# A change to a kernel

A Trainium2 kernel in raw Bass. Each change is traced through the code before it is run; then its result is given, and at the end why.

## The inputs

The reference program's inputs, by name, type and shape:

~~~text
x: float32 [8, 64, 256]
ctx_1024: float32 [8, 1024, 256]
mask_BxSxS2_ik1: int32 [8, 64, 1024]
L0_xattn_w_q: float32 [256, 256]
L0_xattn_w_k: float32 [256, 256]
L0_xattn_w_v: float32 [256, 256]
L0_xattn_w_o: float32 [256, 256]
L0_xattn_b_q: float32 [256]
L0_xattn_b_k: float32 [256]
L0_xattn_b_v: float32 [256]
L0_xattn_b_o: float32 [256]
L0_attn_log_dt: float32 [256, 1]
L0_attn_inv_w_real: float32 [256, 16]
L0_attn_w_imaginary: float32 [256, 16]
L0_attn_B: float32 [256, 16, 2]
L0_attn_P: float32 [1, 256, 16, 2]
L0_attn_C: float32 [256, 16, 2]
L0_attn_D: float32 [256]
L0_ffn_keys: float32 [16, 256]
L0_ffn_w1: float32 [16, 1024, 256]
L0_ffn_b1: float32 [16, 1024]
L0_ffn_w2: float32 [16, 256, 1024]
L0_ffn_b2: float32 [16, 256]
L0_ffn_rw: float32 [16, 256]
L0_ffn_rb: float32 [16]
L1_xattn_gamma: float32 [256]
L1_xattn_beta: float32 [256]
L1_attn_W_in: float32 [1024, 256]
L1_attn_W_out: float32 [256, 512]
L1_attn_W_sB: float32 [16, 512]
L1_attn_W_sC: float32 [16, 512]
L1_attn_W_sD1: float32 [128, 512]
L1_attn_W_sD2: float32 [512, 128]
L1_attn_conv_w: float32 [512, 1, 4]
L1_attn_conv_b: float32 [512]
L1_attn_A_param: float32 [512, 16]
L1_attn_D_param: float32 [512]
L1_ffn_gate_w: float32 [8, 256]
L1_ffn_wg: float32 [8, 128, 256]
L1_ffn_wu: float32 [8, 128, 256]
L1_ffn_wd: float32 [8, 256, 128]
L1_ffn_sg: float32 [128, 256]
L1_ffn_su: float32 [128, 256]
L1_ffn_sd: float32 [256, 128]
~~~

## The kernel

This version passes the check below. Parts that the changes do not touch are left out, as marked.

~~~python
from contextlib import ExitStack
import concourse.bass as bass
import numpy as np
from concourse import mybir
F32 = mybir.dt.float32
F32R = mybir.dt.float32r
I32 = mybir.dt.int32
ACT = mybir.ActivationFunctionType
ALU = mybir.AluOpType
AX = mybir.AxisListType
P = 128
B, S, D = 8, 64, 256
KEYS = 1024
TOK = B * S
TC = TOK // P
DC = D // P
# ... lines 17 to 22 left out
E0, TOP0, F0 = 16, 4, 1024
# ... lines 24 to 29 left out
EW = 2 * DC * F0
UNITS = FC
# ... lines 32 to 38 stand in the diff
LAYERS = 6
Q_BANKS, FIRST_BANKS = (2, 3, 5, 6), (4, 7)
KEYS_AT, VALUES_AT, NEXT_KEYS_AT = (0, 2), (1, 3, 5, 7), (4, 6)
EARLY = 2
# ... lines 43 to 51 stand in the diff
    at, out = 0, {}
    for name, width in widths:
# ... lines 54 to 56 left out
FIRST, FIRST_W = columns([("wq", DC * 2 * D), ("bq", STACKS), ("wk", DC * D), ("bk", DC), ("wv", DC * D)])
TABLE, TABLE_W = columns([
# ... lines 59 to 67 left out
ROWS, ROWS_W = columns([("bv", D), ("bo", D), ("gamma", D), ("beta", D), ("rb", E0)])
def part(tile, layout, name):
    a, b = layout[name]
    return tile[:, a:b]
class Order:
    def __init__(self, eng, sem):
        self.eng, self.sem, self.count = eng, sem, 0
    def mark(self, ins):
        self.count += 1
        ins.then_inc(self.sem, 1)
    def settle(self):
        self.eng.wait_ge(self.sem, self.count)
    def step(self, ins):
        self.mark(ins)
        self.settle()
def over(ap, n, axis):
    ap = ap.unsqueeze(axis)
    shape = list(ap.shape)
    shape[axis] = n
    return ap.broadcast_to(shape)
def build(nc, d, out):
    ctx = ExitStack()
    with ctx:
        names = set()
        def sem(name):
            assert name not in names
            names.add(name)
            return ctx.enter_context(nc.semaphore(name))
# ... lines 96 to 98 left out
        def sb(region, name, shape, dt=F32):
            width = int(np.prod(shape[1:])) * 4
            at = place[region]
            place[region] = at + -(-width // 64) * 64
            assert place[region] <= ends[region], (name, region, place[region] - ends[region])
            return nc.alloc_sbuf_tensor_at(name, shape, dt, offset=at)
        first = sb("common", "first", [P, FIRST_W])
        table = sb("common", "table", [P, TABLE_W])
        later = sb("common", "later", [P, LATER_W])
        rows = sb("common", "rows", [P, ROWS_W])
        b2 = sb("common", "b2", [E0, D])
        X = sb("common", "X", [P, TC, D])
        xn = sb("common", "xn", [P, TC, D])
        xnT = sb("common", "xnT", [P, DC, TOK])
        stats = sb("common", "stats", [P, TC, 6])
        moments = sb("common", "moments", [P, TC, 2])
        vareps = sb("common", "vareps", [P, TC])
        rstd = sb("common", "rstd", [P, TC])
        taps = sb("common", "taps", [P, B, DC])
        key_sum = sb("common", "key_sum", [P, DC, E0])
        key_sq = sb("common", "key_sq", [P, DC, E0])
        stat2 = sb("common", "stat2", [P, TC, 4])
        exp_a = sb("common", "exp_a", [P, CC * NSTATE])
        ident = part(table, TABLE, "ident")
        ones = part(table, TABLE, "ones")
# ... lines 124 to 129 left out
        top = place["phase"]
        ctx_raw = sb("phase", "ctx_raw", [P, DC, KEYS])
        w_kv = [[sb("phase", f"w_{n}_{part_of}", [P, DC, D], F32R) for part_of in ("hi", "lo")] for n in "kv"]
        k_stack = sb("phase", "k_stack", [P, STACKS, KEYS], F32R)
        V = sb("phase", "V", [P, KC, D])
        probs = [sb("phase", f"probs{k}", [P, KEYS]) for k in range(2)]
        probsT = [sb("phase", f"probsT{k}", [P, KC, PAIRS, P]) for k in range(DC)]
        q_part = [sb("phase", f"q_{n}", [P, STACKS, TOK], F32R) for n in ("hi", "lo")]
        q_stack = [sb("phase", f"q_stack_{n}", [P, STACKS, 4, S], F32R) for n in ("hi", "lo")]
        negmax_raw = [sb("phase", f"negmax_raw{k}", [P, 1]) for k in range(2)]
        negmax = [sb("phase", f"negmax{k}", [P, 1]) for k in range(2)]
        sums = [sb("phase", f"sums{k}", [P, PAIRS]) for k in range(DC)]
        inv_sums = [sb("phase", f"inv_sums{k}", [P, PAIRS]) for k in range(DC)]
        inv_diag = sb("phase", "inv_diag", [P, PAIRS, P])
        own = sb("phase", "own", [P, 2, S])
        attn = sb("phase", "attn", [P, DC, P])
        s4 = {n: sb("phase", "s4_" + n, [P, DC * NSTATE]) for n in ("wr", "wi", "ew")}
        s4v = sb("phase", "s4_v", [P, 7, DC * NSTATE])
        s4t = sb("phase", "s4_t", [P, DC * NSTATE])
        s4g = [sb("phase", f"s4_g{k}", [P, MODES, DC * NSTATE]) for k in range(6)]
        s4p = sb("phase", "s4_p", [P, 8, MODES * DC, NSTATE])
        s4s = sb("phase", "s4_s", [P, 14, MODES, DC])
        s4dt = sb("phase", "s4_dt", [P, DC])
        s4l = [sb("phase", f"s4_l{k}", [P, B, DC, MODES]) for k in range(2)]
        place["phase"] = top
        conv = [sb("phase", f"conv{k}", [P, DC, TOK]) for k in range(2)]
        raw = staged + [sb("phase", f"raw{k % WB}", [P, EW]) for k in range(3, WB + 1)]
        raw = raw[-1:] + raw[:-1]
        mid = [sb("phase", f"mid{k}", [P, P]) for k in range(HB)]
        xT = [sb("phase", f"xT{k}", [P, DC, P]) for k in range(2)]
# ... lines 160 to 166 stand in the diff
        nth = sb("phase", "nth", [P, TC, E0])
        chosen = sb("phase", "chosen", [P, TC, TOP0, E0])
        past = sb("phase", "past", [P, E0, TOP0 - 1])
        extra = sb("phase", "extra", [P, E0])
        extra_sum = sb("phase", "extra_sum", [P, E0])
        shift = sb("phase", "shift", [P, E0])
        shifted = sb("phase", "shifted", [P, TC, E0])
        slot = sb("phase", "slot", [P, TC, E0])
        slot_f = sb("phase", "slot_f", [P, TC, TOP0])
        ended = sb("phase", "ended", [1, OVER, E0])
        owner_f = sb("phase", "owner_f", [1, OVER])
        gate_of = sb("phase", "gate_of", [P, TC, TOP0, E0])
# ... lines 179 to 194 stand in the diff
        restart = sb("common", "restart", [P, TC, E0])
        earlier = sb("common", "earlier", [P, P + 1])
        slots = sb("common", "slots", [P, TC * TOP0], I32)
        owner = sb("common", "owner", [1, OVER], I32)
        gate_top = sb("common", "gate_top", [P, TC, TOP0])
        assert place["common"] <= base + FIRST_W * 4
        place["common"] = common_end
        x_slots = nc.dram_tensor("x_slots", (TILES * P, D), F32, kind="Internal").ap()
# ... lines 203 to 205 left out
        mask = [sb("phase", f"mask{k}", [P, KEYS], I32) for k in range(2)]
        ctxT2, ctxN2 = [], []
        for p in range(TC):
            ctxT2.append(sb("phase" if p else "stage", f"ctxT2{p}", [P, 2, DC, KEYS]))
            ctxN2.append(sb("phase" if p else "stage", f"ctxN2{p}", [P, 2, KC, D]))
        probs2 = [sb("phase", f"probs2{k}", [P, KEYS]) for k in range(2)]
        probsT2 = [sb("phase", "probsT20", [P, KC, P])]
        mask += [sb("phase", f"mask{p}", [P, KEYS], I32) for p in range(2, TC)]
        place["phase"] = top
        probsT2.append(sb("phase", "probsT21", [P, KC, P]))
        place["phase"] = top
        place["stage"] = base + STAGE_AT
        Bbc = sb("phase", "Bbc", [P, NSTATE, TOK])
        Cbc = sb("phase", "Cbc", [P, NSTATE, TOK])
        a_pad = sb("phase", "a_pad", [P, CC, B, S + KER - 1])
        aT = sb("phase", "aT", [P, CC, TOK])
        gT = sb("phase", "gT", [P, CC, TOK])
        delta = sb("phase", "delta", [P, CC, TOK])
        drive = sb("phase", "drive", [P, CC, TOK])
        conv_acc = sb("phase", "conv_acc", [P, CC, TOK])
        gated_sum = sb("phase", "gated_sum", [P, TOK])
# ... lines 227 to 232 left out
        wf = [sb("phase", f"wf{k}", [P, 3 * D]) for k in range(FB)]
        place["phase"] = top
        f_hi = [sb("phase", f"f_hi{k}", [P, 3 * D], F32R) for k in range(FB)]
        f_lo = [sb("phase", f"f_lo{k}", [P, 3 * D], F32R) for k in range(FB)]
        x1_hi = sb("phase", "x1_hi", [P, DC, TOK], F32R)
        x1_lo = sb("phase", "x1_lo", [P, DC, TOK], F32R)
        act_f = [sb("phase", f"act_f{k}", [P, TOK]) for k in range(FB)]
        hid_f = [sb("phase", f"hid_f{k}", [P, TOK]) for k in range(FB)]
        hid_hi = [sb("phase", f"hid_hi{k}", [P, TOK], F32R) for k in range(FB)]
        hid_lo = [sb("phase", f"hid_lo{k}", [P, TOK], F32R) for k in range(FB)]
        logits1 = sb("phase", "logits1", [P, TC, ROUTED1])
        above1 = sb("phase", "above1", [P, TC, ROUTED1, ROUTED1])
        tied1 = sb("phase", "tied1", [P, TC, ROUTED1, ROUTED1])
        rank1 = sb("phase", "rank1", [P, TC, ROUTED1])
        best1 = sb("phase", "best1", [P, TC])
        gate1 = sb("phase", "gate1", [P, TC, E1])
        banks = ctx.enter_context(nc.psum_tensor("banks", [P, 8, 512], F32))
        def pb(i):
            return banks[:, i, :] if isinstance(i, int) else banks[:, bass.ds(i, 1), :].rearrange("p a n -> p (a n)")
# ... lines 252 to 257 left out
        dve_step, pool_step = sem("dve_step"), sem("pool_step")
        stats_ready, moments_ready, var_ready, rstd_ready, xn_ready = (
            sem(n) for n in ("stats_ready", "moments_ready", "var_ready", "rstd_ready", "xn_ready"))
        pair_var_ready, pair_rstd_ready = sem("pair_var_ready"), sem("pair_rstd_ready")
        xt_done, xt0_ready, xt1_ready = sem("xt_done"), sem("xt0_ready"), sem("xt1_ready")
# ... lines 263 to 271 left out
        out_done, x_updated = sem("out_done"), sem("x_updated")
# ... lines 273 to 275 left out
        zeroed, sel_ready, counted, slots_ready, scattered = (
            sem(n) for n in ("zeroed", "sel_ready", "counted", "slots_ready", "scattered"))
        rows_turned, xT_ready, y_taken = (sem(n) for n in ("rows_turned", "xT_ready", "y_taken"))
        rows_loaded = [sem(f"rows_loaded{k}") for k in range(len(X_PIECES) - 1)]
        y_stored = [sem(f"y_stored{k}") for k in range(YB)]
        gathered = [sem(f"gathered{t}") for t in range(TC)]
        keys_ready, logits_done, ssq_ready = sem("keys_ready"), sem("logits_done"), sem("ssq_ready")
        centred, gate_exp, gate_ready = sem("centred"), sem("gate_exp"), sem("gate_ready")
# ... lines 284 to 291 left out
        early_turned, early_ready = sem("early_turned"), sem("early_ready")
# ... lines 293 to 317 left out
        def norm_of(k, t):
            return TC * (k - 1) + t + 1
        def piece_at(b, step, last=False):
# ... lines 321 to 323 left out
        def _(sp):
# ... lines 325 to 334 left out
            def expert(i):
                if i < E0:
                    of = d["w0"][i]
                else:
                    if i == E0:
                        sp.wait_ge(slots_ready, 2)
                    e = sp.value_load(owner[0:1, i - E0:i - E0 + 1], min_val=0, max_val=E0 - 1)
                    of = d["w0"][bass.ds(e, 1)].rearrange("a p n -> p (a n)")
                sp.dma_start(raw[i % WB][:], of).then_inc(raw_loaded[i % WB], 16)
# ... lines 344 to 349 left out
            for k, pieces in enumerate((piece_at(B - 2, VALUES_AT[-1]), 8 * B)):
                sp.wait_ge(proj_done, pieces)
                expert(k + 1)
            sp.wait_ge(x_updated, 1)
            sp.wait_ge(pads_ready, 1)
            sp.dma_start(x_slots.rearrange("(p a) n -> p (a n)", p=P).rearrange("p (k n) -> p k n", k=8), over(zero[:], 8, 1))\
                .then_inc(zeroed, 16)
            sp.wait_ge(taps_ready, 1)
            for i in (0, 3, 4):
                expert(i)
            sp.wait_ge(x_updated, 2)
            for m in range(TC):
# ... lines 362 to 368 stand in the diff
                    expert(i + WB)
                if i >= TILES - WB and i < TILES - 1:
                    p, normal = divmod(i - (TILES - WB), 2)
                    (context_N if normal else context_T)(p)
            sp.wait_ge(gathered[0], 16 * TOP0)
            context_T(2)
            context_N(2)
            sp.wait_ge(gathered[1], 16 * TOP0)
            context_T(3)
            sp.wait_ge(x_updated, 3)
            context_N(3)
            sp.wait_ge(x_updated, 4)
            for k in range(FB):
                sp.dma_start(wf[k][:], d["w1"][k]).then_inc(wf_loaded[k], 16)
            with sp.Fori(0, E1 // FB - 1) as n:
                for k in range(FB):
                    sp.wait_ge(f_lo_ready, FB * n + (k + 1))
                    sp.dma_start(wf[k][:], d["w1"][bass.ds(FB * n + (FB + k), 1)].rearrange("a p n -> p (a n)"))\
                        .then_inc(wf_loaded[k], 16)
            sp.wait_ge(x_updated, LAYERS)
            sp.dma_start(out.rearrange("(c p) n -> p c n", p=P), X[:]).then_inc(stored, 16)
            sp.wait_ge(stored, 16)
        @block.gpsimd
        def _(pool):
            order = Order(pool, pool_step)
            def rstd_of(k, t):
                pool.wait_ge(var_ready, norm_of(k, t))
# ... lines 396 to 418 left out
            def filter_taps():
# ... lines 420 to 485 left out
                flat = s4p[:].rearrange("p k m n -> p (k m) n")
# ... lines 487 to 540 left out
                nc.gpsimd.tensor_tensor(taps[:, 0, :], taps[:, 0, :], part(later, LATER, "D"), add).then_inc(taps_ready, 1)
# ... lines 542 to 620 left out
            def injected(m):
                for g in range(GROUPS):
# ... lines 623 to 630 left out
                    nc.gpsimd.tensor_tensor(inject[g % 2][:], Bbc[:, GS * g:GS * (g + 1), :],
                                            over(drive[:, m, :], GS, 1), ALU.mult).then_inc(inject_ready, 1)
# ... lines 633 to 645 left out
            def split_low1(n):
                for k in range(FB):
                    pool.wait_ge(f_hi_ready, FB * n + (k + 1))
                    nc.gpsimd.tensor_tensor(f_lo[k][:], wf[k][:], f_hi[k][:].bitcast(F32), ALU.subtract).then_inc(f_lo_ready, 1)
# ... lines 650 to 655 left out
        def _(act):
            def transposed(k):
                act.wait_ge(xt_done, 2 * k - 1)
# ... lines 659 to 665 stand in the diff
            def context_high(b, k):
                act.wait_ge(ctx_loaded, 16 * b + 16)
                for c in range(DC):
                    nc.scalar.activation(ctx_hi[k][:, c, :], ctx_raw[:, c, :], ACT.Copy).then_inc(ctx_hi_ready, 1)
            def key_piece(piece, c, half, bank=4):
                act.wait_ge(proj_done, piece)
                for g in range(2):
                    at = slice(64 * g, 64 * g + 64)
                    nc.scalar.activation(k_stack[at, DC * c + g, half * 512:(half + 1) * 512], pb(bank)[at, :], ACT.Identity,
                                         bias=part(first, FIRST, "bk")[at, c:c + 1]).then_inc(k_hi_ready, 1)
# ... lines 676 to 692 left out
            def second_half(b, i):
                c, j = divmod(i, PAIRS)
                act.wait_ge(t_done, 16 * b + 2 * i + 2)
                nc.scalar.activation(probsT[c][:, KC // 2:KC, j, :], pb(6).rearrange("p (k n) -> p k n", n=P),
                                     ACT.Copy).then_inc(pt1_ready, 1)
            act.wait_ge(loaded["first"], 16)
# ... lines 699 to 710 left out
            nc.scalar.activation(s4dt[:], part(later, LATER, "log_dt"), ACT.Exp).then_inc(s4_exp, 1)
            nc.scalar.activation(s4["ew"][:], part(later, LATER, "inv_w"), ACT.Exp).then_inc(s4_exp, 1)
# ... lines 713 to 718 left out
            transposed(2)
# ... lines 720 to 730 stand in the diff
            for i in range(TILES):
# ... lines 732 to 737 left out
                for u in range(UNITS):
                    n = UNITS * i + u
                    act.wait_ge(up_done, n + 1)
                    if n >= HB:
# ... lines 742 to 755 stand in the diff
                nc.scalar.activation(probs2[k][:], probs2[k][:], ACT.Exp, bias=stat2[:, p, 0:1], scale=1.0 / 16,
                                     accum_out=stat2[:, p, 1:2]).then_inc(exp2_done, 1)
            def turned_half(p, half, ready):
                act.wait_ge(turned2, 2 * p + 1 + half)
                if p >= 2:
# ... lines 761 to 779 stand in the diff
                act.wait_ge(conv1_ready, m + 1)
                nc.scalar.activation(aT[:, m, :], conv_acc[:, m, :], ACT.Silu).then_inc(a_silu, 1)
            conv_w = part(later, LATER, "conv_w").rearrange("p (c k) -> p c k", c=CC)
            for m in range(CC):
                act.wait_ge(ag_done, m + 1)
                nc.scalar.activation(conv_acc[:, m, :], pb(2 + m), ACT.Identity, scale=conv_w[:, m, KER - 1:KER],
                                     bias=part(later, LATER, "conv_b")[:, m:m + 1]).then_inc(first_tap, 1)
# ... lines 787 to 792 left out
            nc.scalar.activation(exp_a[:], part(later, LATER, "a_param"), ACT.Exp, scale=-1.0).then_inc(expa_ready, 1)
            act.wait_ge(low_done, 1)
            nc.scalar.activation(lowT[:], pb(7), ACT.Copy).then_inc(low_ready, 1)
# ... lines 796 to 878 left out
        def _(dve):
# ... lines 880 to 1011 left out
            dve.sem_inc(x_updated, 1)
            dve.wait_ge(x_updated, 1)
            norm_begin(2, TC - 1)
# ... lines 1015 to 1028 stand in the diff
            for c in range(DC):
                order.step(nc.vector.tensor_scalar(conv[0][:, c, :], xnT[:, c, :], taps[:, 0, c:c + 1], None, ALU.mult))
                for l in range(1, B):
                    later_cols = conv[0][:, c, l * S:TOK]
                    ins = nc.vector.scalar_tensor_tensor(later_cols, xnT[:, c, 0:TOK - l * S], taps[:, l, c:c + 1],
# ... lines 1034 to 1042 left out
            last.then_inc(x_updated, 1)
            def top(values, n, before, count, greater, equal, place_of):
                one, other = over(values, n, 3), over(values, n, 2)
                order.step(nc.vector.tensor_tensor(greater, other, one, ALU.is_gt))
                yield
                order.step(nc.vector.tensor_tensor(equal, other, one, ALU.is_equal))
                yield
                lower = over(part(table, TABLE, before), TC, 1)
                flat = equal.rearrange("p t a b -> p t (a b)")
                order.step(nc.vector.tensor_tensor(flat, flat, lower, ALU.mult))
                yield
                order.step(nc.vector.tensor_tensor(greater, greater, equal, ALU.add))
# ... lines 1055 to 1083 stand in the diff
                order.step(nc.vector.tensor_tensor_scan(extra_sum[:], unit[:, 0:E0], extra[:], 0.0, ALU.mult, ALU.add))
                order.step(nc.vector.tensor_tensor(shift[:], extra_sum[:], extra[:], ALU.subtract))
                order.step(nc.vector.scalar_tensor_tensor(shift[:], shift[:], float(P), over_row[:], ALU.mult, ALU.add))
                order.step(nc.vector.scalar_tensor_tensor(shifted[:], before, float(P), over(shift[:], TC, 1), ALU.is_ge, ALU.mult))
# ... lines 1088 to 1091 left out
            def owners():
                order.step(nc.vector.tensor_tensor(ended[:], over(extra_sum[0:1, :], OVER, 1), over(inc[0:1, 0:OVER], E0, 2), ALU.is_lt))
                order.step(nc.vector.tensor_reduce(owner_f[:], ended[:], AX.X, ALU.add))
# ... lines 1095 to 1101 stand in the diff
                dve.wait_ge(gate_ready, 1)
                order.step(nc.vector.tensor_tensor(gate_of[:], chosen[:], over(gate[:], TOP0, 2), ALU.mult))
                order.step(nc.vector.tensor_reduce(gate_top[:], gate_of[:], AX.X, ALU.add))
            def take_rows(i):
                dve.wait_ge(rows_turned, i + 1)
                if i >= 2:
                    dve.wait_ge(up_done, UNITS * (i - 1))
                nc.vector.tensor_copy(xT[i % 2][:].rearrange("p c n -> p (c n)"), pb(TURN_BANK)[:, 0:DC * P]).then_inc(xT_ready, 1)
            def take_tile(i):
                dve.wait_ge(down_done, UNITS * (i + 1))
                if i >= YB:
                    dve.wait_ge(y_stored[i % YB], 16 * (i // YB))
# ... lines 1114 to 1134 stand in the diff
                take_tile(i)
            def combine(t):
                dve.wait_ge(gathered[t], 16 * TOP0)
# ... lines 1138 to 1149 left out
            def normalise(p):
# ... lines 1151 to 1157 left out
                nc.vector.scalar_tensor_tensor(scaled, raw, moments[:, p, 0:1], part(rows, ROWS, "gamma"),
                                               ALU.subtract, ALU.mult).then_inc(mixed_taken, 1)
# ... lines 1160 to 1162 left out
            def arrive(t):
# ... lines 1164 to 1166 left out
                dve.wait_ge(xn_ready, norm_of(4, t))
                order.mark(nc.vector.tensor_tensor(X[:, t, :], X[:, t, :], part(rows, ROWS, "beta"), ALU.add))
            def leave(p):
                order.settle()
                if p == TC - 1:
                    dve.sem_inc(x_updated, 1)
# ... lines 1173 to 1180 left out
            dve.sem_inc(x_updated, 1)
            for p in range(TC):
                if p + 2 < TC:
# ... lines 1184 to 1190 stand in the diff
                dve.wait_ge(first_tap, m + 1)
                dve.wait_ge(a_ready, m + 1)
                y = conv_acc[:, m, :].rearrange("p (b s) -> p b s", b=B)
                for k in range(KER - 1):
                    ins = nc.vector.scalar_tensor_tensor(y, a_pad[:, m, :, k:k + S], conv_w[:, m, k:k + 1], y, ALU.mult, ALU.add)
# ... lines 1196 to 1279 left out
            def route():
                dve.wait_ge(gate1_exp, 1)
                order.step(nc.vector.tensor_reduce(best1[:], logits1[:], AX.X, ALU.add))
                order.step(nc.vector.reciprocal(best1[:], best1[:]))
                order.step(nc.vector.tensor_tensor(logits1[:], logits1[:], over(best1[:], ROUTED1, 2), ALU.mult))
                yield from top(logits1[:], ROUTED1, "before1", TOP1, above1[:], tied1[:], rank1[:])
                dve.wait_ge(gate1_ready, 1)
                nc.vector.tensor_tensor(gate1[:, :, 0:ROUTED1], logits1[:], rank1[:], ALU.mult).then_inc(gate1_ready, 1)
                dve.wait_ge(gate1_ready, 2)
# ... lines 1289 to 1331 left out
        def _(pe):
            def mm(o, lhsT, rhs, start, stop):
                return nc.tensor.matmul(o, lhsT, rhs, start=start, stop=stop)
            def weights(tile, layout, name, parts):
                return part(tile, layout, name).rearrange("p (c n) -> p c n", c=parts)
            def transpose_tokens(k, tiles=range(TC), in_banks=(0, 1)):
                for t in tiles:
                    pe.wait_ge(xn_ready, norm_of(k, t))
                    for c in range(DC):
                        done = nc.tensor.transpose(pb(in_banks[c])[:, t * P:(t + 1) * P], xn[:, t, c * P:(c + 1) * P], ident)
                        if k == 5 and t == TC - 2 and c == DC - 1:
                            done.then_inc(early_turned, 1)
                        if t == TC - 1:
                            done.then_inc(xt_done, 1)
# ... lines 1346 to 1465 left out
            for h in range(2):
                for t in (2 * h, 2 * h + 1):
                    for c in range(DC):
                        pe.wait_ge(silu_ready, c + 1)
# ... lines 1470 to 1483 stand in the diff
                if u == 0:
                    pe.wait_ge(raw_loaded[i % WB], 16 * (i // WB + 1))
                    pe.wait_ge(xT_ready, i + 1)
# ... lines 1487 to 1492 left out
            def down(n):
# ... lines 1494 to 1497 left out
                at = EW // 2 + u * D
# ... lines 1499 to 1522 stand in the diff
            up(1)
            for n in range(TILES * UNITS):
                i, u = divmod(n, UNITS)
                if u == 0 and i + 1 < TILES:
                    turn_rows(i + 1)
# ... lines 1528 to 1555 stand in the diff
                            last = mm(pb(2 * k + half)[64 * b:64 * b + 64, :], xnT[:, c, p * P + S * b:p * P + S * (b + 1)],
                                      ctxT2[p][:, b, c, half * 512:(half + 1) * 512], c == 0, c == DC - 1)
# ... lines 1558 to 1567 left out
            def mix2(p):
# ... lines 1569 to 1573 left out
                for kc in range(KC):
                    for b in range(2):
# ... lines 1576 to 1589 stand in the diff
                mix2(p)
            w_in = weights(later, LATER, "w_in", DC)
            def project_in(o, m, cols=slice(0, TOK)):
                for c in range(DC):
# ... lines 1594 to 1605 stand in the diff
            def project_low(m):
                pe.wait_ge(a_silu, m + 1)
                return mm(pb(7), w_sd1[:, m, :], aT[:, m, :], m == 0, m == CC - 1)
# ... lines 1609 to 1619 left out
            for m in range(CC):
                pe.wait_ge(a_ready, m + 1)
                mm(pb(2 + m), w_sd2[:, m * P:(m + 1) * P], lowT[:], True, True).then_inc(step_done, 1)
# ... lines 1623 to 1720 left out
                    down1(n, k)
# ... lines 1722 to 1729 stand in the diff
                    last = mm(pb(6)[:, t * ROUTED1:(t + 1) * ROUTED1], xnT[:, c, t * P:(t + 1) * P], gate_w[:, c, :],
# ... lines 1731 to 1815 left out
~~~

## The check

Each version is built for the chip and then run in the instruction-level simulator with its race detector on. The run must end, and the outputs must be finite and agree with the reference within bounds. A version can fail by a data race, a semaphore race, a deadlock, NaN or inf, wrong values, a read of memory that it has not written, or a refusal by the build. The simulator fills memory that was never written with NaN and refuses most reads of bytes that still belong to an earlier tile.

## Change 1, to the kernel above

~~~diff
--- before.py
+++ after.py
@@ -32,7 +32,8 @@
 OVER = E0 - 1
 TILES = E0 + OVER
 WB, HB, YB = 5, 4, 4
-X_PIECES = (0, 4, 14, TILES)
+HOT = 3
+X_PIECES = (HOT, HOT + 4, 16, TILES)
 GS = 2
 GROUPS = NSTATE // GS
 FB = 3
@@ -43,9 +44,9 @@
 UNITS1 = CC * GROUPS
 HELD_BANKS, Y_BANK, GATE_BANK, B_BANKS, C_BANK = (0, 2), 2, 3, (6, 3), 7
 EARLY_IN = 1
-X_BANKS, X1_BANKS = (6, 7), (4, 5)
+X1_BANKS = (4, 5)
 UP_BANKS, DOWN_BANKS, TURN_BANK = (0, 1, 7), (4, 5), 6
-EARLY_BANKS = (7, 6, 7, 7)
+EARLY_BANKS, ROUTE_BANKS = (7, 6, 7, 7), (7, 6, 7, 6)
 STACKS = D // 64
 STAGE_AT, PHASE_AT, PLAN_END = 51 * 1024, 83 * 1024, 207 * 1024
 def columns(widths):
@@ -160,7 +161,10 @@
         y_tile = [sb("phase", f"y_tile{k}", [P, D]) for k in range(YB)]
         logits = sb("phase", "logits", [P, TC, E0])
         sumsq = sb("phase", "sumsq", [P, TC])
-        rank = sb("phase", "rank", [P, TC, E0])
+        largest = sb("phase", "largest", [P, TC, 8])
+        above = sb("phase", "above", [P, TC, E0])
+        tied = sb("phase", "tied", [P, TC, E0])
+        more = sb("phase", "more", [P, TC])
         best = sb("phase", "best", [P, TC])
         gate = sb("phase", "gate", [P, TC, E0])
         gateT = sb("phase", "gateT", [E0, TC, P])
@@ -179,16 +183,20 @@
         assert place["phase"] <= top + 72 * 1024, place["phase"] - top
         place["phase"] = top + 72 * 1024
         aliased = place["phase"]
-        x_rows = sb("phase", "x_rows", [P, TILES, D])
+        x_rows = sb("phase", "x_rows", [P, TILES - HOT, D])
+        hot = [sb("phase", f"hot{i}", [P, TC, P]) for i in range(HOT)]
         place["phase"] = aliased + 16 * 1024
         y_rows = sb("phase", "y_rows", [P, TC * TOP0, D])
         place["phase"] = aliased
-        above = sb("phase", "above", [P, TC, E0, E0])
-        tied = sb("phase", "tied", [P, TC, E0, E0])
         squares = sb("phase", "squares", [P, TC, D])
         place["common"], common_end = base, place["common"]
         zero = sb("common", "zero", [P, TILES * D // 8])
-        inc = sb("common", "inc", [P, E0])
+        inc = sb("common", "inc", [P, P])
+        picked = sb("common", "picked", [P, E0, TC + 2])
+        afresh = sb("common", "afresh", [P, E0, TC + 2])
+        sel = sb("common", "sel", [P, TC, E0])
+        passed = sb("common", "passed", [P, E0, TC + 2])
+        pos = sb("common", "pos", [P, TC, E0])
         by_tile = sb("common", "by_tile", [P, E0])
         first_row = sb("common", "first_row", [P, E0])
         over_row = sb("common", "over_row", [P, E0])
@@ -362,7 +370,7 @@
                 sp.dma_start(mask[m][:], d["mask"][m * P:(m + 1) * P]).then_inc(mask_loaded, 16)
             sp.wait_ge(scattered, 16 * TC * TOP0)
             for k, (a, b) in enumerate(zip(X_PIECES, X_PIECES[1:])):
-                sp.dma_start(x_rows[:, a:b, :], x_slots.rearrange("(t p) n -> p t n", p=P)[:, a:b, :]).then_inc(rows_loaded[k], 16)
+                sp.dma_start(x_rows[:, a - HOT:b - HOT, :], x_slots.rearrange("(t p) n -> p t n", p=P)[:, a:b, :]).then_inc(rows_loaded[k], 16)
             for i in range(TILES):
                 sp.wait_ge(down_done, UNITS * (i + 1))
                 if i + WB < TILES:
@@ -659,7 +667,7 @@
                 nc.scalar.activation(xnT[:, 0, :], pb(0), ACT.Copy).then_inc(xt0_ready, 1)
             def token_high(k, in_banks, to, ready, low_ready):
                 for c in range(DC):
-                    act.wait_ge(xt_done, 2 * k - 3 + c)
+                    act.wait_ge(xt_done, 2 * k - 5 + c)
                     nc.scalar.activation(to[:, c, :], pb(in_banks[c]), ACT.Copy).then_inc(ready, 1)
                 act.wait_ge(low_ready, 1)
                 nc.scalar.activation(xnT[:, 0, :], pb(in_banks[0]), ACT.Copy).then_inc(xt0_ready, 1)
@@ -720,11 +728,14 @@
             for c in range(DC):
                 act.wait_ge(conv_ready, c + 1)
                 nc.scalar.activation(conv[1][:, c, :], conv[0][:, c, :], ACT.Silu).then_inc(silu_ready, 1)
+            def take_tokens(p, first, banks):
+                act.wait_ge(early_turned, first + p + 1)
+                nc.scalar.activation(xnT[:, :, p * P:(p + 1) * P], pb(banks[p])[:, 0:DC * P].rearrange("p (c n) -> p c n", c=DC),
+                                     ACT.Copy).then_inc(early_ready, 1)
             for t in range(TC):
                 act.wait_ge(xn_ready, norm_of(3, t))
                 nc.scalar.activation(squares[:, t, :], xn[:, t, :], ACT.Square, accum_out=sumsq[:, t:t + 1]).then_inc(ssq_ready, 1)
-            act.wait_ge(xt_done, 5)
-            nc.scalar.activation(xnT[:, 0, :], pb(X_BANKS[0]), ACT.Copy).then_inc(xt0_ready, 1)
+                take_tokens(t, 0, ROUTE_BANKS)
             act.wait_ge(centred, 1)
             nc.scalar.activation(gate[:], logits[:], ACT.Exp).then_inc(gate_exp, 1)
             b1 = part(later, LATER, "b1")
@@ -742,14 +753,10 @@
                         act.wait_ge(down_done, n - (HB - 1))
                     nc.scalar.activation(mid[n % HB][:], pb(UP_BANKS[n % 3])[:, 0:P], ACT.Gelu,
                                          bias=b1[:, bass.ds(at + u, 1)]).then_inc(gelu_done, 1)
-                if i == 0:
+                if i == 2:
                     act.wait_ge(gate_turned, 1)
                     nc.scalar.activation(gateT[:], pb(3)[0:E0, :].rearrange("e (t n) -> e t n", t=TC), ACT.Copy)\
                         .then_inc(gateT_ready, 1)
-            def take_tokens(p):
-                act.wait_ge(early_turned, p + 1)
-                nc.scalar.activation(xnT[:, :, p * P:(p + 1) * P], pb(EARLY_BANKS[p])[:, 0:DC * P].rearrange("p (c n) -> p c n", c=DC),
-                                     ACT.Copy).then_inc(early_ready, 1)
             def weights2(p):
                 k = p % 2
                 act.wait_ge(max2_ready, p + 1)
@@ -761,19 +768,19 @@
                     act.wait_ge(mixed_done, p - 1)
                 nc.scalar.activation(probsT2[p % 2][:, half * KC // 2:(half + 1) * KC // 2, :], pb(4 + half).rearrange("p (k n) -> p k n", n=P),
                                      ACT.Copy).then_inc(ready, 1)
-            take_tokens(0)
-            take_tokens(1)
+            take_tokens(0, TC, EARLY_BANKS)
+            take_tokens(1, TC, EARLY_BANKS)
             for p in range(TC):
                 weights2(p)
                 turned_half(p, 0, left2_ready)
                 turned_half(p, 1, right2_ready)
                 if p + 2 < TC:
-                    take_tokens(p + 2)
+                    take_tokens(p + 2, TC, EARLY_BANKS)
             early = slice(0, TOK - P)
-            act.wait_ge(early_turned, TC + 1)
+            act.wait_ge(early_turned, 2 * TC + 1)
             for c in range(DC):
                 nc.scalar.activation(xnT[:, c, early], pb(c)[:, early], ACT.Copy).then_inc(early_ready, 1)
-            act.wait_ge(xt_done, 7)
+            act.wait_ge(xt_done, 5)
             nc.scalar.activation(xnT[:, 0, TOK - P:TOK], pb(0)[:, TOK - P:TOK], ACT.Copy).then_inc(xt0_ready, 1)
             act.wait_ge(pads_ready, 2)
             def silu_a(m):
@@ -1015,14 +1022,17 @@
             norm_tile(2, TC - 1)
             transposed(2)
             unit = part(table, TABLE, "ones")
-            order.step(nc.vector.tensor_tensor_scan(inc[:], unit[:, 0:E0], unit[:, 0:E0], 0.0, ALU.mult, ALU.add))
-            order.mark(nc.vector.tensor_scalar(by_tile[:], inc[:], float(P), None, ALU.mult))
-            order.mark(nc.vector.tensor_scalar(first_row[:], inc[:], float(P), -float(P), ALU.mult, ALU.add))
-            order.mark(nc.vector.tensor_scalar(over_row[:], inc[:], -float(P), float(P * E0), ALU.mult, ALU.add))
+            order.step(nc.vector.tensor_tensor_scan(inc[:], unit, unit, 0.0, ALU.mult, ALU.add))
+            order.mark(nc.vector.tensor_scalar(by_tile[:], inc[:, 0:E0], float(P), None, ALU.mult))
+            order.mark(nc.vector.tensor_scalar(first_row[:], inc[:, 0:E0], float(P), -float(P), ALU.mult, ALU.add))
+            order.mark(nc.vector.tensor_scalar(over_row[:], inc[:, 0:E0], -float(P), float(P * E0), ALU.mult, ALU.add))
             order.mark(nc.vector.memset(earlier[:, 0:1], 0.0))
             order.mark(nc.vector.tensor_tensor_scan(earlier[:, 1:P + 1], unit, ident, 0.0, ALU.mult, ALU.add))
-            order.step(nc.vector.memset(restart[:], 1.0))
+            order.mark(nc.vector.memset(picked[:], 0.0))
+            order.mark(nc.vector.memset(restart[:], 1.0))
+            order.step(nc.vector.memset(afresh[:], 1.0))
             order.mark(nc.vector.memset(restart[:, :, 0:1], 0.0))
+            order.mark(nc.vector.memset(afresh[:, :, 0:1], 0.0))
             dve.wait_ge(taps_ready, 1)
             dve.wait_ge(xt0_ready, 2)
             dve.wait_ge(xt1_ready, 2)
@@ -1055,29 +1065,43 @@
                 yield
                 order.step(nc.vector.tensor_reduce(place_of, greater, AX.X, ALU.add))
                 order.step(nc.vector.tensor_scalar(place_of, place_of, float(count), None, ALU.is_lt))
+            def flat(tile):
+                return tile.rearrange("p a b -> p (a b)")
             def router():
-                dve.wait_ge(logits_done, 1)
-                dve.wait_ge(ssq_ready, TC)
-                rb = rank[:, 0, :]
-                order.step(nc.vector.tensor_tensor(rb, pb(2)[:, TC * E0:(TC + 1) * E0], part(rows, ROWS, "rb"), ALU.add))
                 for t in range(TC):
-                    last = nc.vector.scalar_tensor_tensor(logits[:, t, :], pb(2)[:, t * E0:(t + 1) * E0], sumsq[:, t:t + 1], rb,
-                                                          ALU.subtract, ALU.add)
-                order.step(last)
-                yield from top(logits[:], E0, "before0", TOP0, above[:], tied[:], rank[:])
-                dve.sem_inc(sel_ready, 1)
+                    dve.wait_ge(logits_done, t + 1)
+                    dve.wait_ge(ssq_ready, t + 1)
+                    order.step(nc.vector.scalar_tensor_tensor(logits[:, t, :], pb(2)[:, t * E0:(t + 1) * E0], sumsq[:, t:t + 1],
+                                                              part(rows, ROWS, "rb"), ALU.subtract, ALU.add))
+                    order.mark(nc.vector.max(largest[:, t, :], logits[:, t, :]))
+                order.settle()
+                least = over(largest[:, :, TOP0 - 1], E0, 2)
+                order.mark(nc.vector.tensor_tensor(above[:], logits[:], least, ALU.is_gt))
+                order.step(nc.vector.tensor_tensor(tied[:], logits[:], least, ALU.is_equal))
+                order.mark(nc.vector.tensor_reduce(more[:], above[:], AX.X, ALU.add))
+                order.step(nc.vector.tensor_tensor_scan(flat(nth[:]), flat(restart[:]), flat(tied[:]), 0.0, ALU.mult, ALU.add))
+                order.step(nc.vector.tensor_tensor(nth[:], nth[:], over(more[:], E0, 2), ALU.add))
+                order.step(nc.vector.scalar_tensor_tensor(tied[:], nth[:], float(TOP0), tied[:], ALU.is_le, ALU.mult))
+                nc.vector.tensor_tensor(picked[:, :, 1:TC + 1].rearrange("p e t -> p t e"), above[:], tied[:], ALU.add).then_inc(sel_ready, 1)
+                order.mark(nc.vector.tensor_tensor(sel[:], above[:], tied[:], ALU.add))
+                dve.wait_ge(sel_ready, 1)
+                nc.vector.tensor_tensor_scan(flat(passed[:]), flat(afresh[:]), flat(picked[:]), 0.0, ALU.mult, ALU.add)                    .then_inc(sel_ready, 1)
+                order.settle()
             def centre():
-                order.step(nc.vector.tensor_reduce(best[:], logits[:], AX.X, ALU.max))
-                nc.vector.tensor_tensor(logits[:], logits[:], over(best[:], E0, 2), ALU.subtract).then_inc(centred, 1)
+                nc.vector.tensor_tensor(logits[:], logits[:], over(largest[:, :, 0], E0, 2), ALU.subtract).then_inc(centred, 1)
             def count_within():
-                order.step(nc.vector.tensor_tensor_scan(nth[:].rearrange("p t e -> p (t e)"), restart[:].rearrange("p t e -> p (t e)"),
-                                                        rank[:].rearrange("p t e -> p (t e)"), 0.0, ALU.mult, ALU.add))
-                order.step(nc.vector.tensor_tensor(nth[:], nth[:], rank[:], ALU.mult))
+                order.step(nc.vector.tensor_tensor_scan(flat(nth[:]), flat(restart[:]), flat(sel[:]), 0.0, ALU.mult, ALU.add))
+                order.step(nc.vector.tensor_tensor(nth[:], nth[:], sel[:], ALU.mult))
                 order.mark(nc.vector.tensor_tensor(chosen[:], over(nth[:], TOP0, 2),
                                                    over(over(inc[:, 0:TOP0], TC, 1), E0, 3), ALU.is_equal))
+            def one_hot(i):
+                nc.vector.tensor_tensor(hot[i][:], over(pos[:, :, i], P, 2), over(inc[:], TC, 1), ALU.is_equal).then_inc(sel_ready, 1)
             def place_rows():
                 dve.wait_ge(counted, 1)
-                before, total = pb(3)[:, 0:TC * E0].rearrange("p (t e) -> p t e", t=TC), pb(3)[:, TC * E0:(TC + 1) * E0]
+                found = pb(3)[:, 0:E0 * (TC + 1)].rearrange("p (e t) -> p t e", t=TC + 1)
+                before, total = found[:, 0:TC, :], found[:, TC, :]
+                order.step(nc.vector.scalar_tensor_tensor(pos[:], before, 1.0, sel[:], ALU.add, ALU.mult))
+                one_hot(0)
                 order.mark(nc.vector.tensor_tensor(slot[:], before, over(first_row[:], TC, 1), ALU.add))
                 order.step(nc.vector.tensor_tensor(past[:], over(total, TOP0 - 1, 2), over(by_tile[:, 0:TOP0 - 1], E0, 1), ALU.is_gt))
                 order.step(nc.vector.tensor_reduce(extra[:], past[:], AX.X, ALU.add))
@@ -1095,7 +1119,7 @@
                 nc.vector.tensor_scalar(owner[:], owner_f[:], float(E0 - 1), None, ALU.min).then_inc(slots_ready, 1)
             def gates():
                 dve.wait_ge(gate_exp, 1)
-                order.step(nc.vector.tensor_tensor(gate[:], gate[:], rank[:], ALU.mult))
+                order.step(nc.vector.tensor_tensor(gate[:], gate[:], sel[:], ALU.mult))
                 order.step(nc.vector.tensor_reduce(best[:], gate[:], AX.X, ALU.add))
                 order.step(nc.vector.reciprocal(best[:], best[:]))
                 nc.vector.tensor_tensor(gate[:], gate[:], over(best[:], E0, 2), ALU.mult).then_inc(gate_ready, 1)
@@ -1114,21 +1138,21 @@
                 nc.vector.tensor_copy(y_tile[i % YB][:], pb(DOWN_BANKS[i % 2])[:, 0:D]).then_inc(y_taken, 1)
             dve.wait_ge(x_updated, 2)
             layer_norm(3)
-            dve.wait_ge(xt_done, 6)
-            nc.vector.tensor_copy(xnT[:, 1, :], pb(X_BANKS[1])).then_inc(xt1_ready, 1)
-            for _ in router():
-                pass
+            router()
             count_within()
             centre()
             order.settle()
             place_rows()
+            take_rows(0)
+            for i in range(1, HOT):
+                one_hot(i)
             owners()
-            gates()
-            take_rows(0)
             for i in range(TILES):
                 if i + 1 < TILES:
                     take_rows(i + 1)
-                if i == 1:
+                if i == 0:
+                    gates()
+                if i == 3:
                     dve.wait_ge(bias_done, 1)
                     order.step(nc.vector.tensor_tensor(
                         X[:], X[:], banks[:, 2:4, :].rearrange("p a (t n) -> p (a t) n", n=D), ALU.add))
@@ -1184,7 +1208,7 @@
                     greatest(p + 2)
                 normalise(p)
                 leave(p)
-            dve.wait_ge(xt_done, 8)
+            dve.wait_ge(xt_done, 6)
             nc.vector.tensor_copy(xnT[:, 1, TOK - P:TOK], pb(1)[:, TOK - P:TOK]).then_inc(xt1_ready, 1)
             conv_w = part(later, LATER, "conv_w").rearrange("p (c k) -> p c k", c=CC)
             for m in range(CC):
@@ -1470,14 +1494,28 @@
                         last = nc.tensor.transpose(pb(2 + h)[:, (t % 2) * D + c * P:(t % 2) * D + (c + 1) * P],
                                                    conv[1][:, c, t * P:(t + 1) * P], ident)
                 last.then_inc(back_done, 1)
-            transpose_tokens(3, in_banks=X_BANKS)
+            def turn_tokens(k, p, banks):
+                pe.wait_ge(xn_ready, norm_of(k, p))
+                for c in range(DC):
+                    last = nc.tensor.transpose(pb(banks[p])[:, c * P:(c + 1) * P], xn[:, p, c * P:(c + 1) * P], ident)
+                last.then_inc(early_turned, 1)
+            def dispatch(i):
+                pe.wait_ge(sel_ready, i + 3)
+                if i:
+                    pe.wait_ge(xT_ready, i)
+                for c in range(DC):
+                    for t in range(TC):
+                        last = mm(pb(TURN_BANK)[:, c * P:(c + 1) * P], xn[:, t, c * P:(c + 1) * P], hot[i][:, t, :], t == 0, t == TC - 1)
+                last.then_inc(rows_turned, 1)
             def turn_rows(i):
+                if i < HOT:
+                    return dispatch(i)
                 if i in X_PIECES:
                     pe.wait_ge(rows_loaded[X_PIECES.index(i)], 16)
                 if i:
                     pe.wait_ge(xT_ready, i)
                 for c in range(DC):
-                    last = nc.tensor.transpose(pb(TURN_BANK)[:, c * P:(c + 1) * P], x_rows[:, i, c * P:(c + 1) * P], ident)
+                    last = nc.tensor.transpose(pb(TURN_BANK)[:, c * P:(c + 1) * P], x_rows[:, i - HOT, c * P:(c + 1) * P], ident)
                 last.then_inc(rows_turned, 1)
             def up(n):
                 i, u = divmod(n, UNITS)
@@ -1499,24 +1537,26 @@
                 mm(pb(DOWN_BANKS[i % 2])[:, 0:D], mid[n % HB][:], raw[i % WB][:, at:at + D], u == 0, u == UNITS - 1).then_inc(down_done, 1)
             def count_rows():
                 pe.wait_ge(sel_ready, 1)
-                sel = rank[:].rearrange("p t e -> p (t e)")
-                mm(pb(3)[:, 0:TC * E0], earlier[:, 0:P], sel, True, False)
-                for t in range(1, TC):
-                    mm(pb(3)[:, t * E0:TC * E0], ones, sel[:, 0:(TC - t) * E0], False, t == TC - 1)
-                for t in range(TC):
-                    last = mm(pb(3)[:, TC * E0:(TC + 1) * E0], ones, sel[:, t * E0:(t + 1) * E0], t == 0, t == TC - 1)
-                last.then_inc(counted, 1)
-            def route():
+                mm(pb(3)[:, 0:E0 * (TC + 1)], earlier[:, 0:P], picked[:, :, 1:TC + 2], True, False)
+                pe.wait_ge(sel_ready, 2)
+                mm(pb(3)[:, 0:E0 * (TC + 1)], ones, passed[:, :, 0:TC + 1], False, True).then_inc(counted, 1)
+            def square_keys():
+                pe.wait_ge(x_updated, 2)
                 pe.wait_ge(keys_ready, 2)
-                pe.wait_ge(xt0_ready, 3)
-                pe.wait_ge(xt1_ready, 3)
-                for t in range(TC):
-                    for c in range(DC):
-                        mm(pb(2)[:, t * E0:(t + 1) * E0], xnT[:, c, t * P:(t + 1) * P], key_sum[:, c, :], c == 0, c == DC - 1)
                 for c in range(DC):
-                    last = mm(pb(2)[:, TC * E0:(TC + 1) * E0], ones, key_sq[:, c, :], c == 0, c == DC - 1)
+                    mm(pb(2)[:, 0:TC * E0], ones, over(key_sq[:, c, :], TC, 1), c == 0, False)
+            def route(t):
+                pe.wait_ge(early_ready, t + 1)
+                for c in range(DC):
+                    last = mm(pb(2)[:, t * E0:(t + 1) * E0], xnT[:, c, t * P:(t + 1) * P], key_sum[:, c, :], False, c == DC - 1)
                 last.then_inc(logits_done, 1)
-            route()
+            square_keys()
+            turn_tokens(3, 0, ROUTE_BANKS)
+            turn_tokens(3, 1, ROUTE_BANKS)
+            for t in range(TC):
+                route(t)
+                if t + 2 < TC:
+                    turn_tokens(3, t + 2, ROUTE_BANKS)
             count_rows()
             turn_rows(0)
             up(0)
@@ -1528,28 +1568,23 @@
                 if n + 2 < TILES * UNITS:
                     up(n + 2)
                 down(n)
-                if i == 0 and u == 5:
+                if i == 2 and u == 5:
                     pe.wait_ge(gate_ready, 1)
                     for t in range(TC):
                         last = nc.tensor.transpose(pb(3)[0:E0, t * P:(t + 1) * P], gate[:, t, :], ident)
                     last.then_inc(gate_turned, 1)
-                if i == 1 and u == 2:
+                if i == 3 and u == 2:
                     pe.wait_ge(gateT_ready, 1)
                     pe.wait_ge(loaded["b2"], 16)
                     for t in range(TC):
                         last = mm(pb(2 + t // 2)[:, (t % 2) * D:(t % 2 + 1) * D], gateT[:, t, :], b2[:], True, True)
                     last.then_inc(bias_done, 1)
-            def turn_tokens(p):
-                pe.wait_ge(xn_ready, norm_of(4, p))
-                for c in range(DC):
-                    last = nc.tensor.transpose(pb(EARLY_BANKS[p])[:, c * P:(c + 1) * P], xn[:, p, c * P:(c + 1) * P], ident)
-                last.then_inc(early_turned, 1)
             def score2(p):
                 k = p % 2
                 pe.wait_ge(ctxT2_loaded[p], raw_loads(p + 1) + 16)
                 if p >= 2:
                     pe.wait_ge(max2_ready, p - 1)
-                pe.wait_ge(early_ready, p + 1)
+                pe.wait_ge(early_ready, TC + p + 1)
                 for half in range(2):
                     for c in range(DC):
                         for b in range(2):
@@ -1576,14 +1611,14 @@
                         last = mm(pb(6 + p % 2)[64 * b:64 * b + 64, 0:D], probsT2[p % 2][:, kc, S * b:S * (b + 1)], ctxN2[p][:, b, kc, :],
                                   kc == 0, kc == KC - 1)
                 last.then_inc(mixed_done, 1)
-            turn_tokens(0)
+            turn_tokens(4, 0, EARLY_BANKS)
             score2(0)
-            turn_tokens(1)
+            turn_tokens(4, 1, EARLY_BANKS)
             score2(1)
             turn2(0)
             for p in range(TC):
                 if p + 2 < TC:
-                    turn_tokens(p + 2)
+                    turn_tokens(4, p + 2, EARLY_BANKS)
                     score2(p + 2)
                 if p + 1 < TC:
                     turn2(p + 1)
@@ -1594,12 +1629,12 @@
                     last = mm(o[:, cols], w_in[:, c, m * P:(m + 1) * P], xnT[:, c, cols], c == 0, c == DC - 1)
                 return last
             transpose_tokens(5, range(TC - 1))
-            pe.wait_ge(early_ready, TC + DC)
+            pe.wait_ge(early_ready, 2 * TC + DC)
             for m in range(EARLY_IN):
                 project_in(pb(2 + m), m, slice(0, TOK - P))
             transpose_tokens(5, [TC - 1])
-            pe.wait_ge(xt0_ready, 4)
-            pe.wait_ge(xt1_ready, 4)
+            pe.wait_ge(xt0_ready, 3)
+            pe.wait_ge(xt1_ready, 3)
             for m in range(CC):
                 project_in(pb(2 + m), m, slice(TOK - P if m < EARLY_IN else 0, TOK)).then_inc(ag_done, 1)
             w_sd1, w_sbc = weights(later, LATER, "w_sd1", CC), weights(later, LATER, "w_sbc", CC)
@@ -1722,8 +1757,8 @@
             pe.sem_inc(down1_done, FB)
             pe.wait_ge(x1_lo_ready, DC)
             gate_up(0, 0)
-            pe.wait_ge(xt0_ready, 5)
-            pe.wait_ge(xt1_ready, 5)
+            pe.wait_ge(xt0_ready, 4)
+            pe.wait_ge(xt1_ready, 4)
             gate_w = weights(later, LATER, "gate_w", DC)
             for t in range(TC):
                 for c in range(DC):
~~~

### Trace

1. Hunks in order.
- Constants: `HOT = 3`, `X_PIECES = (3, 7, 16, 31)`, `X_BANKS` gone, `ROUTE_BANKS = (7, 6, 7, 6)`.
- Phase tiles: `rank` becomes `largest`, `above`, `tied`, `more`; `x_rows` has 28 tiles, then three `hot`; `squares` moves to `aliased`.
- Common tiles: `inc` widens to P; `picked`, `afresh`, `sel`, `passed`, `pos` are new.
- SP: `x_rows` indices shift by HOT.
- ACT: `xt_done` counts, `take_tokens` inside the layer-3 loop, gate copy at `i == 2`.
- DVE: constants, `router`, `one_hot`, `place_rows`, order of `owners`/`gates`, bias at `i == 3`, `xt_done` 6.
- PE: `turn_tokens`, `dispatch`, `count_rows`, `square_keys`, per-tile `route`, shifted `early_ready`, `xt0_ready`, `xt1_ready`.

2. Common space. `zero` 3968, `inc` 512, `picked` 384, `afresh` 384, `sel` 256, `passed` 384, `pos` 256, three rows 192, `restart` 256, `earlier` 576 after rounding, `slots`, `owner`, `gate_top` 192: 7360 bytes. FIRST_W is 1024+4+512+2+512 = 2054 words, 8216 bytes. The assert holds. The added bytes lie over `wk` and `wv`; they are written after `transposed(2)`, once layer 1 has consumed both.

3. Phase space to `gate_of`. `conv` 8192, three raw 49152 (EW 4096 words), `mid` 2048, `xT` 2048, `y_tile` 4096 give 65536. `logits` 256, `sumsq` 64, `largest` 128, `above` 256, `tied` 256, `more` 64, `best` 64, `gate` 256, `gateT` 2048 give 68928. `nth` 256, `chosen` 1024, `past` 192, three of 64, `shifted` 256, `slot` 256, `slot_f` 64, `ended` 960, `owner_f` 64, `gate_of` 1024 give 73216. The limit is 73728; it fits by 512 bytes.

4. Do `hot` tiles meet a live neighbour? They lie at `aliased` + 28672 to 34816. `y_rows` covers +16384 to +32768, filled by the gathers after the tiles, when `dispatch` is long over. `squares` shares bytes with `x_rows` tiles 0 to 3 of the new numbering; those loads wait `scattered`, behind the router, which waits `ssq_ready`. The start of `mask` is in lines 203 to 205, left out; no claim is made on it.

5. Counting. `picked` is [16, 6] with zero columns 0 and 5. `picked[:, :, 1:TC + 2]` gives 80 columns, as does `pb(3)[:, 0:E0 * (TC + 1)]`. For t = 0, `passed[.., 0]` is 0; for t = 2 it holds tiles 0 and 1; for t = 4 the `earlier` part is 0 and `passed[.., 4]` is the total. `afresh` zero at column 0 restarts each expert. `found` reads it back as (e t). Start then accumulate is one group in bank 3. Correct.

6. Selection. `max` gives eight sorted values from 16; entry 3 is the fourth. `nth` counts ties plus `more`, kept while `is_le` 4. Each dependent DVE step settles; the `picked` zeros were settled earlier. The scan waits `sel_ready` 1. `rank` has no reader left in the printed lines.

7. Dispatch. `pos` is (before+1)·sel, compared with `inc` 1 to 128. `sel_ready` reaches 3, 4, 5 for `one_hot` 0, 1, 2, matching `pe.wait_ge(sel_ready, i + 3)`. DVE issues `take_rows(0)` before `one_hot(1)`; PE's `dispatch(0)` needs only 3, so no cycle. Bank 6 reuse waits `xT_ready`. Tile 3 uses `x_rows` index 0 and `rows_loaded[0]`; tile 30 uses index 27. Good.

8. Gates. PE turns them at i = 2, u = 5, in bank 3; DVE finished reading that bank before `gate_ready`. ACT at the end of tile 2 waits `gate_turned`, while PE has already issued that tile's `up` for u = 7. Bias at i = 3 waits `gateT_ready`. DVE's `take_rows(4)` depends on `turn_rows(4)`, issued at u = 0. No cycle.

9. Counts. Dropping `transpose_tokens(3)` removes two `xt_done`: layer 5 is 5, 6, and `token_high` for k = 6 waits 7, 8. `early_turned` runs 4, 8, then 9; `early_ready` 4, 8, 10. They agree. Banks 7 and 6 in layer 3: tile 2 is turned after `route(0)` waited `early_ready` 1, tile 3 after `route(1)` waited 2. Closed.

10. Bank 2, accumulation. `square_keys` waits `x_updated` 2 and starts with c == 0 over all 64 columns, which clears the bits and sets them for these columns. `route(t)` then adds with start False. The sum dot + square, minus `sumsq`, plus `rb` matches the old formula. A zero-step moving operand is only an access pattern; the Trainium skill does not forbid it.

11. Bank 2, two engines. Before, DVE read it only after one `logits_done` following every matmul. Now PE runs `route(0)`, `turn_tokens(3, 2)`, `route(1)`, and DVE reads `pb(2)[:, t * E0:(t + 1) * E0]` after `logits_done` t+1. Can `route(1)` overlap the read for t = 0? `route(t)` waits only `early_ready` t+1. That comes from ACT's `take_tokens`, which waits `early_turned` from PE and follows a square waiting `xn_ready`. `layer_norm(3)` is issued entirely before `router()`, so `xn_ready` depends on no router read. No wait ties PE to DVE's reads.

12. At t = 0, DVE may read columns 0 to 15 on 128 partitions while `route(1)` writes 16 to 31; at t = 2, reads of 32 to 47 may meet `route(3)` on 48 to 63. Only t = 3 is safe. The Trainium skill's PSUM page says a TensorE write and a VectorE read of one bank and quadrant collide even at disjoint columns, raising an error and returning wrong reads, so PSUM must be guarded by bank. The bytes are disjoint, so a purely byte-wise detector would see nothing; the check names bank conflicts only if it looks at banks.

13. Weighing: space, counts, selection and dispatch close. The open place is bank 2, where `route(t + 1)` and the DVE logits read are unordered. The forecast is a PSUM bank conflict during layer 3 routing. What remains for a pass is a detector that compares only bytes.

Verdict before the run: it fails with a data race (chance of passing: 42 in 100).

### Result

The version failed with a data race.

~~~text
PsumBankConflict: PSUM bank conflict (core 0): DVE READ(banks) and the earlier PE WRITE(banks) both use PSUM bank 2, partitions 0-31, and nothing orders them: the earlier instruction is PE instruction #1971 and engine DVE is only synchronized with PE instructions through #1968.
Prior Instruction I-6904 :  PE Matmult wait:S[early_ready]>=2 out=[dt.float32@banks_set+1040:[[4096, 128], [1, 16]]] in=[dt.float32@key_sum_62_set:[[32, 128], [1, 16]], dt.float32@xnT_56_set+128:[[1024, 128], [1, 128]]] start_tensor_calc=False stop_tensor_calc=False tile_size=(128, 128) tile_position=(0, 0) 
Current Instruction I-4444 : DVE TensorScalarPtr wait:S[ssq_ready]>=1 out=[dt.float32@logits_129_set:[[64, 128], [1, 16]]] in=[dt.float32@banks_set+1024:[[4096, 128], [1, 16]], dt.float32@sumsq_130_set:[[4, 128], [1, 1]], dt.float32@rows_52_set+1024:[[1040, 128], [1, 16]]] op0=AluOpType.subtract reverse0=False op1=AluOpType.add reverse1=False apply_transpose=False is_tensor_scalar_addr=False is_scalar_tensor_tensor=True is_tensor_tensor_scan=False negate_second_output=False  update:S[dve_step]++1
~~~

## Trying a fix

Steps 11 and 12 found it: I-6904, waiting `early_ready` 2, is `route(1)` writing bank 2 at +1040; I-4444 is DVE's tile 0 read at +1024. DVE must wait for all TC `logits_done` increments before its first bank 2 read, leaving PE and ACT pipelined.

~~~diff
--- before.py
+++ after.py
@@ -1070,5 +1070,5 @@
             def router():
                 for t in range(TC):
-                    dve.wait_ge(logits_done, t + 1)
+                    dve.wait_ge(logits_done, TC)
                     dve.wait_ge(ssq_ready, t + 1)
                     order.step(nc.vector.scalar_tensor_tensor(logits[:, t, :], pb(2)[:, t * E0:(t + 1) * E0], sumsq[:, t:t + 1],
~~~

The fourth `logits_done` follows every bank 2 matmul of `square_keys` and `route`, and PE next writes that bank for the bias, behind `gateT_ready` and thus the router. No cycle arises: `route` needs only ACT copies, `xn_ready` from the finished `layer_norm(3)` and, through `square_keys`, `x_updated` 2 and `keys_ready` 2, none of which waits for the router. The remaining risk is a second fault, hidden so far, in the new counting scan, the one-hot dispatch or the aliased tiles; the printed counts and extents close. Chance of passing: 84 in 100.

The patched version stopped with an error in the simulator.

~~~text
RuntimeError: I-6904: start=False matmul into banks outside an open accumulation group in that PSUM bank (none started, already stopped, or the data belongs to another group): missing start=True?
~~~

### A second try, on top of the first

The first fault is gone, and another that it hid now shows. I-6904, which the first message gave with `early_ready` 2 and output +1040, is the first matmul of `route(1)`. `square_keys` opens one group in bank 2 over all 64 columns, with start at c == 0 and no stop. `route(0)` adds into it and, at c == DC - 1, passes stop True. That closes the group, so the start False matmul of `route(1)` finds none open. The new line's `c == DC - 1` set it off. Start True in `route` would discard the key squares, so the stop must come once, with t == TC - 1. `count_rows` already stops only at its last matmul, and `dispatch` starts each of its column groups.

~~~diff
--- before.py
+++ after.py
@@ -1549,5 +1549,5 @@
                 pe.wait_ge(early_ready, t + 1)
                 for c in range(DC):
-                    last = mm(pb(2)[:, t * E0:(t + 1) * E0], xnT[:, c, t * P:(t + 1) * P], key_sum[:, c, :], False, c == DC - 1)
+                    last = mm(pb(2)[:, t * E0:(t + 1) * E0], xnT[:, c, t * P:(t + 1) * P], key_sum[:, c, :], False, t == TC - 1 and c == DC - 1)
                 last.then_inc(logits_done, 1)
             square_keys()
~~~

One group now runs from `square_keys` to the last matmul of `route(3)`, and DVE reads only after the fourth `logits_done`. The stop covers just columns 48 to 63 of a group opened on 64; the old `count_rows` stopped its group on the same columns and passed, which speaks for it. The transposes in between use banks 6 and 7. Later parts of the change, from the scans to the dispatch, may still be untried and carry the remaining risk. Chance of passing: 84 in 100.

The patched version passed the check.

The pass confirms the two edits together: one wait for all four `logits_done` counts, and one stop on the last `route` matmul. It gives no separate proof for each hunk of the change, and the patched version was not run on a chip. The wait cures the bank conflict. It gives up the overlap of the DVE's first three logits reads with later `route` matmuls; a separate bank per tile is another place to mend.

## Why change 1 failed

The deciding rule is the PSUM page's: semaphores must guard PSUM by bank and quadrant, not by address. By that page a run on the chip is harmed when the accesses overlap: two engines on one bank and quadrant raise an error and corrupt the reads. In the kernel before the change all routing matmuls into bank 2 came before the single `logits_done`, for which `router` waited.

The second fault has its own rule, from the simulator's message: a matmul with start False, issued as this kernel's `mm` issues it, needs an accumulation group still open in its bank. A group shared by several steps may be stopped only at its last matmul. Before the change each routing product had its own start and stop, and the key squares had columns of their own, so no step depended on a group that another had closed. By the PSUM page the stop flag leaves the written bits as they are, so this second fault is one of the simulator's group rule and not a loss of sums on the chip.

The trace in hindsight. Steps 11 and 12 decided the first fault, with the pair that the message names. The result settles step 12's doubt: the detector compares banks, not only bytes.

Step 10 checked the start flags and not the stop flags, which is where the second fault lay. The patched version keeps its broadcast square and its accumulation, with the stop moved to the last matmul, and that run supports both.

Step 2 is false in "The added bytes lie over `wk` and `wv`": `inc` starts at 3968 and ends at 4480, while on the step's own packing `wq` ends at 4096 and `bq` at 4112, so its growth also covers the last 64 bytes of `wq` and all of `bq`. The sums 7360, 73216 and 34816 recount. The packing in step 2 and the claim that layer 1 has consumed the weights rest on left-out lines.

The two failing runs stopped at the routing, so they do not test the steps about later code. The patched version keeps the code behind those steps, and its run passed.

To carry over. When a change splits one batch of matmuls into per-tile steps that another engine reads one by one, check whether a later step writes the same PSUM bank and quadrant before the earlier read is waited for. Disjoint columns do not separate them. Where the steps share one accumulation group and their matmuls are issued as this kernel's `mm` issues them, check the stop flags as well as the start flags: in the simulator only the last step may close it.
